# A change to a kernel

A Trainium2 kernel in raw Bass. Each change is traced through the code before it is run; then its result is given, and at the end why.

## The inputs

The reference program's inputs, by name, type and shape:

~~~text
L0_attn_hidden_states: float32 [2, 512, 512]
L0_attn_Wq: float32 [512, 4096]
L0_attn_bq: float32 [4096]
L0_attn_Wk: float32 [512, 4096]
L0_attn_bk: float32 [4096]
L0_attn_Wv: float32 [512, 4096]
L0_attn_bv: float32 [4096]
L0_attn_Wo: float32 [4096, 512]
L0_attn_bo: float32 [512]
L0_attn_gq: float32 [4096]
L0_attn_gk: float32 [4096]
L0_ffn_W_base: float32 [512, 512]
L0_ffn_b_base: float32 [512]
L0_ffn_W_gate: float32 [8, 512]
L0_ffn_W_thr: float32 [1, 512]
L0_ffn_b_thr: float32 [1]
L0_ffn_A: float32 [8, 16, 512]
L0_ffn_B: float32 [8, 512, 16]
~~~

## The kernel

This version passes the check below. Parts that the changes do not touch are left out, as marked.

~~~python
from contextlib import ExitStack
import concourse.bass as bass
from concourse import mybir
F32 = mybir.dt.float32
F32R = mybir.dt.float32r
F16 = mybir.dt.float16
ALU = mybir.AluOpType
ACT = mybir.ActivationFunctionType
AX = mybir.AxisListType
P = 128
def build(nc, x, w_qk, w_v, w_o, tables, bo, w_base, w_in, b_t, b_base, b_thr, out):
    NT = x.shape[0]
    D = x.shape[2]
    C = D // P
    HEADS = w_qk.shape[0]
    INNER = HEADS * P
    PAIRS = HEADS // 2
    TB = NT // 2
    S = TB * P
    TOK = NT * P
    E = 8
    R = P // E
    IN = P + E + 1
    WIDE = 2 * P
    LN_EPS, RMS_EPS = 1e-5, 1e-6
    SCORE_SCALE = float(P) ** -0.5
    assert C == TB == 4 and S == 512
    BY_BATCH = [(par, g) for b in range(2) for par in range(2) for g in (2 * b, 2 * b + 1)]
    q_k_scratch = nc.dram_tensor("q_k_scratch", [HEADS, P, 2, TOK], F32, kind="Internal").ap()
    with ExitStack() as ctx:
        def sb(name, shape, dt=F32, stack=ctx):
            return stack.enter_context(nc.sbuf_tensor(name, shape, dt))
        def sem(name):
            return ctx.enter_context(nc.semaphore(name))
        ps = ctx.enter_context(nc.psum_tensor("ps", [P, 8, 512], F32))
        SCORE, YB, VB, OB = 0, 4, 6, 7
        P_UP, V_DOWN = 2.0 ** 14, 2.0 ** -14
        X = (0, 1, 2, 3, 2, 3, 6, 7)
        Z = ((4, 5, 6, 7), (7, 2, 3, 6))
        HIDDEN = (2, 0)
        BASE = ((0, 1, 4, 5), (4, 5, 6, 7))
        HW = (6, 2)
        y = sb("y", [P, NT, D])
        xh = sb("xh", [P, C, TOK], F32R)
        xl = sb("xl", [P, C, TOK], F32R)
        ident = sb("ident", [P, P])
        ones = sb("ones", [P, P])
        tab = sb("tab", [P, 5, HEADS])
        wv_stage = sb("wv_stage", [P, C, 2 * P])
        wv_hi = sb("wv_hi", [P, 2, C, 2 * P], F32R)
        wv_lo = sb("wv_lo", [P, 2, C, 2 * P], F32R)
        wo_stage = sb("wo_stage", [P, 2, D])
        bt_hi = sb("bt_hi", [P, D], F32R)
        bt_lo = sb("bt_lo", [P, D], F32R)
        thr_bias = sb("thr_bias", [P, 1])
        stats = sb("stats", [P, 4, NT, 6])
        mv = sb("mv", [P, 4, NT, 2])
        var_eps = sb("var_eps", [P, 4, NT])
        rstd = sb("rstd", [P, 4, NT])
        nmr = sb("nmr", [P, 4, NT])
        sq_eps = sb("sq_eps", [P, 2 * NT])
        q_k_bias = sb("q_k_bias", [P, 2, 2])
        v_bias = sb("v_bias", [P, 2, 1])
        minus_half = sb("minus_half", [P, 2 * NT])
        rms = sb("rms", [P, 2 * NT])
        neg_max = sb("neg_max", [P, 2, TB])
        row_sum = sb("row_sum", [P, 2, TB])
        row_rec = sb("row_rec", [P, 2, TB])
        row_inv = sb("row_inv", [P, 2, TB])
        sb("step_to_128", [P, 24])
        with ExitStack() as a_only:
            wa_stage = sb("wa_stage", [P, 2, 2, C, P], F32, a_only)
            wa_hi = sb("wa_hi", [P, 2, 2, C, P], F32R, a_only)
            wa_lo = sb("wa_lo", [P, 2, 2, C, P], F32R, a_only)
            qk_out = sb("qk_out", [P, 2, 2, TOK], F32, a_only)
            squares = sb("squares", [P, 2, 2, TOK], F32, a_only)
            acc = sb("acc", [P, 2, TOK], F32, a_only)
        vh = sb("vh", [P, NT, 2 * P], F32R)
        vl = sb("vl", [P, NT, 2 * P], F32R)
        oth = sb("oth", [P, 2, TOK], F32R)
        otl = sb("otl", [P, 2, TOK], F32R)
        pth = sb("pth", [P, TB, S], F32R)
        ptl = sb("ptl", [P, TB, S], F32R)
        wo_hi = sb("wo_hi", [P, 2, 2, D], F32R)
        wo_lo = sb("wo_lo", [P, 2, 2, D], F32R)
        qk_in = sb("qk_in", [P, 4, 2, S])
        qk_hi = sb("qk_hi", [P, 2, 2, S], F32R)
        qk_lo = sb("qk_lo", [P, 2, 2, S], F32R)
        rms_row = sb("rms_row", [P, 2, TOK])
        z = sb("z", [P, TB, S])
        pair_q = sb("pair_q", [P, 2, TB, S], F16)
        pair_k = sb("pair_k", [P, 2, TB, TB, P], F16)
        def factors(b, w):
            return rms_row[:, w, b * S:(b + 1) * S]
        wb_hi = wv_hi[:, :, :, :].rearrange("p a c n -> p (a c n)").rearrange("p (c n) -> p c n", c=C)
        wb_lo = wv_lo[:, :, :, :].rearrange("p a c n -> p (a c n)").rearrange("p (c n) -> p c n", c=C)
        in_hi = wo_hi[:, 0].rearrange("p h n -> p (h n)")[:, 0:w_in.shape[1]]
        in_lo = wo_lo[:, 0].rearrange("p h n -> p (h n)")[:, 0:w_in.shape[1]]
        wb_stage = rms_row[:, :, :].rearrange("p w n -> p (w n)").rearrange("p (c n) -> p c n", c=C)
        in_stage = wo_stage[:, :, :].rearrange("p h n -> p (h n)")[:, 0:w_in.shape[1]]
        bt_stage = wv_stage[:, 2:4, :].rearrange("p a n -> p (a n)")
        last_pth = qk_hi[:, :, :, :].rearrange("p a w n -> p (a w) n")
        last_ptl = qk_lo[:, :, :, :].rearrange("p a w n -> p (a w) n")
        x_again = qk_in[:, :, :, :].rearrange("p a w n -> p (a w) n")
        hw = rms_row[:, 0, :].rearrange("p (b n) -> p b n", b=2)
        hw_hi, hw_lo = pth, ptl
        bb = wv_stage[:, 0:2, :].rearrange("p a n -> p (a n)")
        g_e = sb("g_e", [P, NT, E])
        g_p = ones[:, 0:NT * E].rearrange("p (t e) -> p t e", e=E)
        g_w = ones[:, NT * E:2 * NT * E].rearrange("p (t e) -> p t e", e=E)
        g_s = tab[:, 0:3, :].rearrange("p a h -> p (a h)")[:, 0:10 * NT].rearrange("p (k t) -> p k t", t=NT)
        x_loaded = [sem(f"x_loaded{t}") for t in range(NT)]
        tab_loaded = sem("tab_loaded")
        const_ready = sem("const_ready")
        stats_ready = sem("stats_ready")
        mv_ready = sem("mv_ready")
        chain = sem("chain")
        nmr_ready = sem("nmr_ready")
        var_ready = sem("var_ready")
        rstd_ready = sem("rstd_ready")
        x_normed = [sem("x_normed0"), sem("x_normed1")]
        x_turned = sem("x_turned")
        xh_ready = sem("xh_ready")
        xl_ready = sem("xl_ready")
        wa_loaded = [sem("wa_loaded0"), sem("wa_loaded1")]
        wa_hi_ready = sem("wa_hi_ready")
        wa_lo_ready = sem("wa_lo_ready")
        qk_product = sem("qk_product")
        bias_ready = sem("bias_ready")
        sq_ready = sem("sq_ready")
        qk_out_ready = sem("qk_out_ready")
        acc_ready = sem("acc_ready")
        stored = [sem("stored0"), sem("stored1")]
        col_sums = sem("col_sums")
        rms_ready = sem("rms_ready")
        diag_ready = sem("diag_ready")
        rms_spread = sem("rms_spread")
        rms_row_ready = sem("rms_row_ready")
        y_set = sem("y_set")
        wv_loaded = sem("wv_loaded")
        wo_loaded = sem("wo_loaded")
        wv_hi_ready = sem("wv_hi_ready")
        wv_lo_ready = sem("wv_lo_ready")
        wo_hi_ready = sem("wo_hi_ready")
        wo_lo_ready = sem("wo_lo_ready")
        qk_loaded = [sem(f"qk_loaded{s}") for s in range(4)]
        qk_scaled = sem("qk_scaled")
        qk_hi_ready = sem("qk_hi_ready")
        qk_lo_ready = sem("qk_lo_ready")
        scores_ready = sem("scores_ready")
        max_ready = sem("max_ready")
        exp_ready = sem("exp_ready")
        rec_ready = sem("rec_ready")
        inv_ready = sem("inv_ready")
        high_ready = sem("high_ready")
        low_ready = sem("low_ready")
        turn_begun = sem("turn_begun")
        high_turned = sem("high_turned")
        low_turned = sem("low_turned")
        pth_begun = sem("pth_begun")
        pth_ready = sem("pth_ready")
        ptl_ready = sem("ptl_ready")
        v_product = sem("v_product")
        vh_ready = sem("vh_ready")
        vl_ready = sem("vl_ready")
        y_product = sem("y_product")
        o_product = sem("o_product")
        oth_ready = sem("oth_ready")
        otl_ready = sem("otl_ready")
        y_added = sem("y_added")
        ffn_loaded = sem("ffn_loaded")
        ffn_hi_ready = sem("ffn_hi_ready")
        ffn_lo_ready = sem("ffn_lo_ready")
        bb_loaded = sem("bb_loaded")
        x_reloaded = sem("x_reloaded")
        y_normed = sem("y_normed")
        x_added = sem("x_added")
        z_ready = [sem("z_ready0"), sem("z_ready1")]
        z_turned = sem("z_turned")
        zh_ready = sem("zh_ready")
        zl_ready = sem("zl_ready")
        hidden_ready = sem("hidden_ready")
        gate_in = sem("gate_in")
        gate_exp = sem("gate_exp")
        hw_ready = sem("hw_ready")
        hw_turned = sem("hw_turned")
        hw_hi_ready = sem("hw_hi_ready")
        hw_lo_ready = sem("hw_lo_ready")
        ffn_product = sem("ffn_product")
        ffn_read = sem("ffn_read")
        ffn_normed = sem("ffn_normed")
        out_ready = [sem("out_ready0"), sem("out_ready1")]
        out_stored = sem("out_stored")
        def f32(ap):
            return ap.bitcast(F32)
        block = ctx.enter_context(nc.Block())
        @block.sync
        def _(sp):
            def load_wa(h, par):
                return sp.dma_start(wa_stage[:, par], w_qk[bass.ds(h, 1)].rearrange(
                    "a p w c n -> p (a w) c n")).then_inc(wa_loaded[par], 16)
            for t in range(TB):
                sp.dma_start(y[:, t, :], x[t]).then_inc(x_loaded[t], 16)
            load_wa(0, 0)
            load_wa(1, 1)
            sp.dma_start(tab[:, :, :], tables).then_inc(tab_loaded, 16)
            for t in range(TB, NT):
                sp.dma_start(y[:, t, :], x[t]).then_inc(x_loaded[t], 16)
            sp.dma_start(wv_stage[:, :, :], w_v[0]).then_inc(wv_loaded, 16)
            sp.dma_start(wo_stage[:, :, :], w_o[0]).then_inc(wo_loaded, 16)
            sp.wait_ge(x_turned, NT)
            for t in range(NT):
                sp.dma_start(y[:, t, :], bo).then_inc(y_set, 16)
            def phase_a(i, by_batch=False, last=False):
                for par in range(2):
                    if not last:
                        sp.wait_ge(wa_lo_ready, 2 * i + par + 1)
                        load_wa(2 * i + 2 + par, par)
                    sp.wait_ge(qk_out_ready, 8 * i + (6 + 2 * par if by_batch else 4 * par + 4))
                    sp.dma_start(q_k_scratch[bass.ds(2 * i + par, 1)].rearrange("a p w n -> p (a w) n"),
                                 qk_out[:, par]).then_inc(stored[par], 16)
            phase_a(0, by_batch=True)
            with sp.Fori(1, PAIRS - 1) as i:
                phase_a(i)
            def load_qk(pair, s):
                src = q_k_scratch[bass.ds(2 * pair + s % 2, 1), :, :, (s // 2) * S:(s // 2 + 1) * S]
                sp.dma_start(qk_in[:, s], src.rearrange("a p w n -> p (a w) n")).then_inc(qk_loaded[s], 16)
            sp.wait_ge(stored[0], 16 * (PAIRS - 1))
            sp.wait_ge(stored[1], 16 * (PAIRS - 1))
            for s in range(4):
                load_qk(0, s)
            sp.wait_ge(wv_lo_ready, 2)
            sp.dma_start(wv_stage[:, :, :], w_v[1]).then_inc(wv_loaded, 16)
            phase_a(PAIRS - 1, by_batch=True, last=True)
            sp.wait_ge(stored[0], 16 * PAIRS)
            sp.wait_ge(stored[1], 16 * PAIRS)
            def step(p, s, first=False, weights=True, more=True):
                n = 4 * p + s
                if more:
                    sp.wait_ge(qk_lo_ready, n + 1)
                    load_qk(p + 1, s)
                    if s == 1:
                        sp.wait_ge(wo_lo_ready, 2 * p + 2)
                        sp.dma_start(wo_stage[:, :, :], w_o[bass.ds(p + 1, 1)].rearrange(
                            "a p h n -> p (a h) n")).then_inc(wo_loaded, 16)
                    if s == 3 and weights:
                        sp.wait_ge(wv_lo_ready, 2 * p + 4)
                        sp.dma_start(wv_stage[:, :, :], w_v[bass.ds(p + 2, 1)].rearrange(
                            "a p c n -> p (a c) n")).then_inc(wv_loaded, 16)
                sp.wait_ge(high_ready, 4 * n + 4)
                if not (first and s == 0):
                    sp.wait_ge(pth_ready, n)
                sp.sem_inc(turn_begun, 1)
                sp.dma_start_transpose(pair_k[:, 0].rearrange("p i k q -> p (i k) q"),
                                       pair_q[:, 0].rearrange("p i k -> p (i k)")).then_inc(high_turned, 16)
                sp.wait_ge(low_ready, 4 * n + 4)
                if not (first and s == 0):
                    sp.wait_ge(ptl_ready, n)
                sp.sem_inc(turn_begun, 1)
                sp.dma_start_transpose(pair_k[:, 1].rearrange("p i k q -> p (i k) q"),
                                       pair_q[:, 1].rearrange("p i k -> p (i k)")).then_inc(low_turned, 16)
            for s in range(4):
                step(0, s, first=True)
            with sp.Fori(1, PAIRS - 2) as p:
                for s in range(4):
                    step(p, s)
            for s in range(4):
                step(PAIRS - 2, s, weights=False)
            step(PAIRS - 1, 0, more=False)
            step(PAIRS - 1, 1, more=False)
            sp.wait_ge(qk_scaled, 4 * PAIRS)
            sp.dma_start(wb_stage, w_base).then_inc(ffn_loaded, 16)
            sp.wait_ge(wo_lo_ready, 2 * PAIRS)
            sp.dma_start(in_stage, w_in).then_inc(ffn_loaded, 16)
            sp.wait_ge(wv_lo_ready, 2 * PAIRS)
            sp.dma_start(bt_stage, b_t).then_inc(ffn_loaded, 16)
# ... lines 277 to 288 left out
        def _(pool):
# ... lines 290 to 296 left out
            def inverse_root(dst, src, done):
                roots[0] += 1
                pool.wait_ge(var_ready, roots[0])
                pool.tensor_tensor(dst, src, minus_half[:, 0:src.shape[1]], ALU.pow).then_inc(done, 1)
            def ln_roots(stage, t, k):
                inverse_root(rstd[:, stage, t:t + k], var_eps[:, stage, t:t + k], rstd_ready)
# ... lines 303 to 306 left out
            def phase_a(i, first=False):
                for par in range(2):
                    h = 2 * i + par
                    pool.wait_ge(acc_ready, 2 * h + 4)
                    for w in range(2):
                        pool.wait_ge(sq_ready, 5 + 2 * par + w if first else 4 * h + 3 + w)
                        pool.tensor_tensor(acc[:, w, :], acc[:, w, :], squares[:, par, w, :],
                                           ALU.add).then_inc(acc_ready, 1)
            def split_weights(hi_ready, lo_ready, count, lo, stage, hi):
                pool.wait_ge(hi_ready, count)
                pool.tensor_tensor(lo, stage, f32(hi), ALU.subtract).then_inc(lo_ready, 1)
            def split_wv(pair, slot, c):
                split_weights(wv_hi_ready, wv_lo_ready, 2 * pair + c // 2 + 1,
                              wv_lo[:, slot, c:c + 2, :], wv_stage[:, c:c + 2, :], wv_hi[:, slot, c:c + 2, :])
            def split_wo(pair, slot, h):
                split_weights(wo_hi_ready, wo_lo_ready, 2 * pair + h + 1,
                              wo_lo[:, slot, h, :], wo_stage[:, h, :], wo_hi[:, slot, h, :])
# ... lines 324 to 328 left out
            def add_squares(pos):
                par, g = BY_BATCH[pos]
                w, cols = g % 2, slice(g // 2 * S, (g // 2 + 1) * S)
                pool.wait_ge(acc_ready, 2 * HEADS if pos < 2 else 2 * HEADS + pos - 1)
                pool.wait_ge(sq_ready, 8 * (PAIRS - 1) + pos + 1)
                pool.tensor_tensor(acc[:, w, cols], acc[:, w, cols], squares[:, par, w, cols],
                                   ALU.add).then_inc(acc_ready, 1)
            def rms_roots(b):
                cols = slice(NT * b, NT * b + NT)
                inverse_root(rms[:, cols], sq_eps[:, cols], rms_ready)
            def scale_qk(p, s):
                b = s // 2
                pool.wait_ge(qk_loaded[s], 16 * p + 16)
                pool.tensor_tensor(qk_in[:, s], qk_in[:, s], rms_row[:, :, b * S:(b + 1) * S],
                                   ALU.mult).then_inc(qk_scaled, 1)
            def low_qk(s, m):
                pool.wait_ge(qk_hi_ready, m + 1)
                pool.tensor_tensor(qk_lo[:, s % 2], qk_in[:, s], f32(qk_hi[:, s % 2]),
                                   ALU.subtract).then_inc(qk_lo_ready, 1)
            def prepare_qk(p, s, m):
                scale_qk(p, s)
                low_qk(s, m)
# ... lines 351 to 364 left out
            def high_pt(n, dst):
                pool.wait_ge(high_turned, 16 * n + 16)
                if dst is None:
                    pool.wait_ge(o_product, n)
                pool.sem_inc(pth_begun, 1)
                pool.tensor_copy((pth if dst is None else dst)[:, :, :].rearrange("p k (i q) -> p k i q", i=TB),
                                 pair_k[:, 0].rearrange("p i k q -> p k i q")).then_inc(pth_ready, 1)
            def step(p, s, par, turned=True, prepare=True, weights=True):
# ... lines 373 to 393 left out
            pool.wait_ge(high_turned, 16)
            pool.tensor_copy(pth[:, :, :].rearrange("p k (i q) -> p k i q", i=TB),
                             pair_k[:, 0].rearrange("p i k q -> p k i q")).then_inc(pth_ready, 1)
            low_qk(3, 3)
# ... lines 398 to 411 left out
            high_pt(4 * PAIRS - 2, None)
            high_pt(4 * PAIRS - 1, last_pth)
            pool.wait_ge(ffn_hi_ready, 3)
            pool.tensor_tensor(wb_lo, wb_stage, f32(wb_hi), ALU.subtract).then_inc(ffn_lo_ready, 1)
            pool.tensor_tensor(in_lo, in_stage, f32(in_hi), ALU.subtract).then_inc(ffn_lo_ready, 1)
            pool.tensor_tensor(bt_lo[:, :], bt_stage, f32(bt_hi[:, :]), ALU.subtract).then_inc(ffn_lo_ready, 1)
            def add_x(b):
                for t in range(TB * b + 1, TB * b + TB, 2):
                    pool.wait_ge(y_normed, t - b)
                    pool.tensor_tensor(y[:, t, :], y[:, t, :], x_again[:, t, :], ALU.add).then_inc(x_added, 1)
            def add_ffn(t):
                pool.wait_ge(ffn_normed, t + 1)
                pool.tensor_tensor(y[:, t, :], y[:, t, :], x_again[:, t, :], ALU.add).then_inc(out_ready[0], 1)
# ... lines 425 to 440 left out
        def _(act):
            def split_wa(par, count):
                act.wait_ge(wa_loaded[par], count)
                act.activation(wa_hi[:, par], wa_stage[:, par], ACT.Copy).then_inc(wa_hi_ready, 1)
            def norm_x(*tiles):
                for t in tiles:
                    act.wait_ge(nmr_ready, t // 2 + 1)
                    act.activation(y[:, t, :], y[:, t, :], ACT.Identity, bias=nmr[:, 0, t:t + 1],
                                   scale=rstd[:, 0, t:t + 1]).then_inc(x_normed[0], 1)
            def high_x(b):
                for t in range(TB * b, TB * b + TB):
                    act.wait_ge(x_turned, t + 1)
                    act.activation(xh[:, :, t * P:(t + 1) * P],
                                   ps[:, X[t], :].rearrange("p (c n) -> p c n", c=C), ACT.Copy).then_inc(xh_ready, 1)
# ... lines 455 to 461 left out
            def bias_columns(h, par):
                act.activation(q_k_bias[:, par, :], tab[:, 0:2, bass.ds(h, 1)].rearrange(
                    "p w a -> p (w a)"), ACT.Copy).then_inc(bias_ready, 1)
            def square(par, g, count):
                w, b = g % 2, g // 2
                act.wait_ge(qk_product, count)
                act.activation(squares[:, par, w, b * S:(b + 1) * S], ps[:, 4 * par + g, :],
                               ACT.Square, bias=q_k_bias[:, par, w:w + 1]).then_inc(sq_ready, 1)
# ... lines 470 to 478 left out
            def phase_a(i):
                for par in range(2):
                    split_wa(1 - par, 16 * (i + 1 + par))
                    bias_columns(2 * i + par, par)
                    act.wait_ge(bias_ready, 2 * i + par + 1)
                    act.wait_ge(acc_ready, 4 * i + 2 * par + 2)
                    for g in range(4):
                        square(par, g, 8 * i + 4 * par + g + 1)
            def split_wv(pair, slot, c):
                act.activation(wv_hi[:, slot, c:c + 2, :], wv_stage[:, c:c + 2, :],
                               ACT.Copy).then_inc(wv_hi_ready, 1)
            def split_wo(pair, slot, h):
                act.activation(wo_hi[:, slot, h, :], wo_stage[:, h, :], ACT.Copy).then_inc(wo_hi_ready, 1)
# ... lines 492 to 497 left out
            for pos, (par, g) in enumerate(BY_BATCH[0:7]):
# ... lines 499 to 502 left out
                square(par, g, 8 * (PAIRS - 1) + pos + 1)
            def evacuate_v(item, tile, bank):
                act.wait_ge(v_product, item)
                act.activation(vh[:, tile:tile + 2, :], ps[:, bank, :].rearrange("p (t n) -> p t n", t=2),
                               ACT.Copy, scale=V_DOWN).then_inc(vh_ready, 1)
            def prepare_qk(s, m):
                act.wait_ge(qk_scaled, m + 1)
                act.activation(qk_hi[:, s % 2], qk_in[:, s], ACT.Copy).then_inc(qk_hi_ready, 1)
            def spread(b, banks):
                for w in range(2):
                    act.wait_ge(rms_spread, 2 * b + w + 1)
                    act.activation(factors(b, w), ps[:, banks[w], :],
                                   ACT.Copy).then_inc(rms_row_ready, 1)
# ... lines 516 to 526 left out
            def evacuate_o(s, n, bank=OB):
                act.wait_ge(o_product, n + 1)
                sl, b = s % 2, s // 2
                act.activation(oth[:, sl, b * S:(b + 1) * S], ps[:, bank, :], ACT.Identity,
                               bias=v_bias[:, sl, :]).then_inc(oth_ready, 1)
            def exponentials(n, sl, i):
                act.wait_ge(max_ready, 4 * n + i + 1)
                act.activation(ps[:, SCORE + i, :], ps[:, SCORE + i, :], ACT.Exp, bias=neg_max[:, sl, i:i + 1],
                               accum_out=row_sum[:, sl, i:i + 1]).then_inc(exp_ready, 1)
            def high_halves(n, sl, i, first=False):
                if i == 0:
                    act.wait_ge(inv_ready, n + 1)
                    if not first:
                        act.wait_ge(high_turned, 16 * n)
                act.activation(pair_q[:, 0, i, :], ps[:, SCORE + i, :], ACT.Identity,
                               scale=row_inv[:, sl, i:i + 1]).then_inc(high_ready, 1)
            def v_bias_column(h, sl, n):
                act.activation(v_bias[:, sl, :], tab[:, 4, bass.ds(h, 1)], ACT.Copy).then_inc(bias_ready, 1)
                act.wait_ge(bias_ready, HEADS + n + 1)
# ... lines 546 to 562 left out
            def wo_part(pair, slot, h, used):
                def one():
                    act.wait_ge(wo_loaded, 16 * pair + 16)
                    if used is not None:
                        act.wait_ge(y_product, used)
                    split_wo(pair, slot, h)
                return one
            def wv_part(pair, slot, c):
                def one():
                    act.wait_ge(wv_loaded, 16 * pair + 16)
                    split_wv(pair, slot, c)
                return one
            def nothing():
                pass
            def first_wo():
                act.wait_ge(wo_loaded, 16)
                split_wo(0, 0, 0)
                split_wo(0, 0, 1)
            def pair_of_heads(p, par):
                step(p, 0, wo_part(p, par, 1, 8 * p - 8))
                step(p, 1, wv_part(p + 1, 1 - par, 0))
                step(p, 2, wv_part(p + 1, 1 - par, 2))
                step(p, 3, wo_part(p + 1, 1 - par, 0, 8 * p))
# ... lines 586 to 600 left out
            def ffn_weights():
                act.wait_ge(ffn_loaded, 16 * 4)
                act.activation(wb_hi, wb_stage, ACT.Copy).then_inc(ffn_hi_ready, 1)
                act.activation(bt_hi[:, :], bt_stage, ACT.Copy).then_inc(ffn_hi_ready, 1)
                act.wait_ge(y_product, 8 * PAIRS - 8)
                act.activation(in_hi, in_stage, ACT.Copy).then_inc(ffn_hi_ready, 1)
            def norm_y(b):
                act.wait_ge(nmr_ready, 5 + 2 * b)
                for t in range(TB * b + 1, TB * b + TB):
                    act.activation(y[:, t, :], y[:, t, :], ACT.Identity, bias=nmr[:, 1, t:t + 1],
                                   scale=rstd[:, 1, t:t + 1]).then_inc(y_normed, 1)
            def make_z(b):
                act.wait_ge(nmr_ready, 6 + 2 * b)
                for k in range(0, TB, 2):
                    t = TB * b + k
                    if b:
                        act.wait_ge(z_turned, k + 1)
                    act.activation(z[:, k, :], y[:, t, :], ACT.Identity, bias=nmr[:, 2, t:t + 1],
                                   scale=rstd[:, 2, t:t + 1]).then_inc(z_ready[0], 1)
            def high_z(b, tiles):
                for t in (TB * b + k for k in tiles):
                    act.wait_ge(z_turned, t + 1)
                    act.activation(xh[:, :, t * P:(t + 1) * P],
                                   ps[:, Z[b][t % TB], :].rearrange("p (c n) -> p c n", c=C),
                                   ACT.Copy).then_inc(zh_ready, 1)
            def gate_exps(b):
                gb = slice(TB * b, TB * b + TB)
                act.wait_ge(gate_in, 2 * b + 1)
                act.activation(g_e[:, gb, :], g_e[:, gb, :], ACT.Exp).then_inc(gate_exp, 1)
                act.wait_ge(gate_in, 2 * b + 2)
                act.activation(g_s[:, 1, gb], g_s[:, 0, gb], ACT.Exp, scale=-1.0).then_inc(gate_exp, 1)
            def high_hw(b):
                act.wait_ge(hw_turned, b + 1)
                act.activation(hw_hi[:, b, :], ps[:, HW[b], :], ACT.Copy).then_inc(hw_hi_ready, 1)
            def norm_ffn(t, count):
                act.wait_ge(nmr_ready, count)
                act.activation(x_again[:, t, :], x_again[:, t, :], ACT.Identity, bias=nmr[:, 3, t:t + 1],
                               scale=rstd[:, 3, t:t + 1]).then_inc(ffn_normed, 1)
            LAST = 4 * PAIRS - 1
# ... lines 640 to 658 left out
        def _(pe):
            def three(outp, lhs, rhs, first, last):
                pe.matmul(outp, lhs[0], rhs[0], start=first, stop=False)
                pe.matmul(outp, lhs[0], rhs[1], start=False, stop=False)
                return pe.matmul(outp, lhs[1], rhs[0], start=False, stop=last)
            pe.wait_ge(const_ready, 4)
            def turn_x(b):
                for t in range(TB * b, TB * b + TB):
                    pe.wait_ge(x_normed[t % 2], t // 2 + 1)
                    for c in range(C):
                        ins = pe.transpose(ps[:, X[t], c * P:(c + 1) * P], y[:, t, c * P:(c + 1) * P], ident[:, :])
                    ins.then_inc(x_turned, 1)
            def q_or_k(par, g):
                w, b = g % 2, g // 2
                cols = slice(b * S, (b + 1) * S)
                for c in range(C):
                    ins = three(ps[:, 4 * par + g, :], (wa_hi[:, par, w, c], wa_lo[:, par, w, c]),
                                (xh[:, c, cols], xl[:, c, cols]), c == 0, c == C - 1)
                ins.then_inc(qk_product, 1)
# ... lines 678 to 687 left out
            def phase_a(i):
                for par in range(2):
                    pe.wait_ge(wa_lo_ready, 2 * i + par + 1)
                    for g in range(4):
                        q_or_k(par, g)
            with pe.Fori(1, PAIRS - 1) as i:
                phase_a(i)
            def v_item(slot, tile, bank):
                for k in range(2):
                    cols = slice((tile + k) * P, (tile + k + 1) * P)
                    for c in range(C):
                        ins = three(ps[:, bank, 2 * P * k:2 * P * (k + 1)], (xh[:, c, cols], xl[:, c, cols]),
                                    (wv_hi[:, slot, c], wv_lo[:, slot, c]), c == 0, c == C - 1)
                ins.then_inc(v_product, 1)
            def column_sums(b, bank):
                for w in range(2):
                    for t in range(TB):
                        col = NT * b + TB * w + t
                        tok = slice((TB * b + t) * P, (TB * b + t + 1) * P)
                        ins = pe.matmul(ps[:, bank, col:col + 1], acc[:, w, tok], ones[:, 0:1],
                                        start=True, stop=True)
                ins.then_inc(col_sums, 1)
            def spread(b, banks):
                for w in range(2):
                    pe.wait_ge(diag_ready, 2 * b + w + 1)
                    pe.matmul(ps[:, banks[w], :], ones[:, :], factors(b, w),
                              start=True, stop=True).then_inc(rms_spread, 1)
# ... lines 715 to 733 left out
            pe.wait_ge(vl_ready, 1)
            def y_item(slot, tile, bank):
                cols = slice(tile * P, (tile + 1) * P)
                for h in range(2):
                    ins = three(ps[:, bank, :], (oth[:, h, cols], otl[:, h, cols]),
                                (wo_hi[:, slot, h, :], wo_lo[:, slot, h, :]), h == 0, h == 1)
                ins.then_inc(y_product, 1)
            def scores(n, sl, first=False):
                for i in range(TB):
                    if not first:
                        pe.wait_ge(low_ready, 4 * n - 3 + i)
                    rows = slice(i * P, (i + 1) * P)
                    three(ps[:, SCORE + i, :], (qk_hi[:, sl, 0, rows], qk_lo[:, sl, 0, rows]),
                          (qk_hi[:, sl, 1, :], qk_lo[:, sl, 1, :]), True, True).then_inc(scores_ready, 1)
            def attend(n, sl, b, bank=OB, turned=None):
                pe.wait_ge(pth_ready, n + 1)
                pe.wait_ge(ptl_ready, n + 1)
                high, low = turned or (pth, ptl)
                d = slice(sl * P, (sl + 1) * P)
                for k in range(TB):
                    ins = three(ps[:, bank, :], (vh[:, TB * b + k, d], vl[:, TB * b + k, d]),
                                (high[:, k, :], low[:, k, :]), k == 0, k == TB - 1)
                ins.then_inc(o_product, 1)
# ... lines 757 to 764 left out
            def values(p, s, par, n):
                pair, slot = (p + 1, 1 - par) if s == 3 else (p, par)
                pe.wait_ge(wv_lo_ready, 2 * pair + 2)
                pe.wait_ge(vl_ready, n + 1)
                v_item(slot, 2 * ((s + 1) % 4), VB)
            def step(p, s, par):
                n = 4 * p + s
                pe.wait_ge(qk_lo_ready, n + 1)
                scores(n, s % 2)
                values(p, s, par, n)
                rows(p, s, par, n)
                attend(n - 1, (s - 1) % 2, (s - 1) % 4 // 2)
# ... lines 777 to 805 left out
            N = 4 * PAIRS - 2
# ... lines 807 to 824 left out
            pe.wait_ge(y_added, 2 * N - 3)
            attend(N + 1, 1, 1, bank=VB, turned=(last_pth, last_ptl))
            pe.wait_ge(otl_ready, N + 2)
            pe.wait_ge(y_added, 2 * N)
            for t in range(TB):
                y_item(1, TB + t, SCORE + t)
            def turn_z(b, tiles):
                for k in tiles:
                    pe.wait_ge(z_ready[k % 2], 2 * b + k // 2 + 1)
                    for c in range(C):
                        ins = pe.transpose(ps[:, Z[b][k], c * P:(c + 1) * P],
                                           z[:, k, c * P:(c + 1) * P], ident[:, :])
                    ins.then_inc(z_turned, 1)
            def hidden(b):
                for k in range(TB):
                    t = TB * b + k
                    pe.wait_ge(zl_ready, t + 1)
                    cols = slice(t * P, (t + 1) * P)
                    half = slice(WIDE * (k % 2), WIDE * (k % 2 + 1))
                    for c in range(C):
                        rhs = slice(c * IN, c * IN + WIDE)
                        ins = three(ps[:, HIDDEN[b] + k // 2, half], (xh[:, c, cols], xl[:, c, cols]),
                                    (in_hi[:, rhs], in_lo[:, rhs]), c == 0, c == C - 1)
                ins.then_inc(hidden_ready, 1)
            def base(b, k, parts=range(C)):
                cols = slice((TB * b + k) * P, (TB * b + k + 1) * P)
                for c in parts:
                    three(ps[:, BASE[b][k], :], (xh[:, c, cols], xl[:, c, cols]),
                          (wb_hi[:, c, :], wb_lo[:, c, :]), c == 0, False)
            def turn_hw(b):
                pe.wait_ge(hw_ready, b + 1)
                for k in range(TB):
                    ins = pe.transpose(ps[:, HW[b], k * P:(k + 1) * P], hw[:, b, k * P:(k + 1) * P], ident[:, :])
                ins.then_inc(hw_turned, 1)
            def experts(b, k):
                pe.wait_ge(hw_lo_ready, b + 1)
                cols = slice(k * P, (k + 1) * P)
                three(ps[:, BASE[b][k], :], (hw_hi[:, b, cols], hw_lo[:, b, cols]), (bt_hi[:, :], bt_lo[:, :]),
                      False, True).then_inc(ffn_product, 1)
            turn_z(0, range(TB))
            pe.wait_ge(ffn_lo_ready, 3)
            pe.wait_ge(y_added, 2 * N + TB)
            hidden(0)
            for k in range(TB):
                base(0, k)
            turn_hw(0)
            turn_z(1, (0, 1, 2))
            for k in range(TB):
                experts(0, k)
            turn_z(1, (3,))
            pe.wait_ge(ffn_read, 2)
            hidden(1)
            pe.wait_ge(ffn_read, TB)
            for k in range(3):
                base(1, k)
            turn_hw(1)
            base(1, 3, range(C // 2))
            for k in range(3):
                experts(1, k)
            base(1, 3, range(C // 2, C))
            experts(1, 3)
        @block.vector
        def _(dve):
            links, measured, roots = [0], [0], [0]
            def link(ins):
                links[0] += 1
                ins.then_inc(chain, 1)
                dve.wait_ge(chain, links[0])
            def tile_stats(src, stage, t):
                dve.bn_stats(stats[:, stage, t, :], src[:, t, :]).then_inc(stats_ready, 1)
            def tile_moments(stage, t):
                measured[0] += 1
                dve.wait_ge(stats_ready, measured[0])
                dve.bn_aggr(mv[:, stage, t, :], stats[:, stage, t, :]).then_inc(mv_ready, 1)
            def moments(src, stage, tiles, before=None):
                for j, t in enumerate(tiles):
                    if before:
                        before(t)
                    tile_stats(src, stage, t)
                    if j:
                        tile_moments(stage, tiles[j - 1])
                tile_moments(stage, tiles[-1])
            def variances(stage, t, k):
                tiles = slice(t, t + k)
                dve.wait_ge(mv_ready, measured[0])
                dve.tensor_scalar(var_eps[:, stage, tiles], mv[:, stage, tiles, 1], LN_EPS, None,
                                  ALU.add).then_inc(var_ready, 1)
            def wait_roots():
                roots[0] += 1
                dve.wait_ge(rstd_ready, roots[0])
            def offsets(stage, t, k):
                tiles = slice(t, t + k)
                wait_roots()
                dve.scalar_tensor_tensor(out=nmr[:, stage, tiles], in0=mv[:, stage, tiles, 0], scalar=-1.0,
                                         in1=rstd[:, stage, tiles], op0=ALU.mult,
                                         op1=ALU.mult).then_inc(nmr_ready, 1)
            def low_wa(par):
                dve.tensor_tensor(wa_lo[:, par], wa_stage[:, par], f32(wa_hi[:, par]),
                                  ALU.subtract).then_inc(wa_lo_ready, 1)
            def norm_x(b):
                for t in (TB * b, TB * b + 2):
                    moments(y, 0, (t, t + 1), before=lambda t: dve.wait_ge(x_loaded[t], 16))
                    variances(0, t, 2)
                for t in (TB * b + 1, TB * b + 3):
                    offsets(0, t - 1, 2)
                    dve.tensor_scalar(y[:, t, :], y[:, t, :], mv[:, 0, t, 0:1], rstd[:, 0, t:t + 1],
                                      ALU.subtract, ALU.mult).then_inc(x_normed[1], 1)
            def low_x(b):
                for t in range(TB * b, TB * b + TB):
                    dve.wait_ge(xh_ready, t + 1)
                    cols = slice(t * P, (t + 1) * P)
                    dve.tensor_tensor(xl[:, :, cols], ps[:, X[t], :].rearrange("p (c n) -> p c n", c=C),
                                      f32(xh[:, :, cols]), ALU.subtract).then_inc(xl_ready, 1)
            norm_x(0)
            dve.wait_ge(wa_hi_ready, 1)
            low_wa(0)
            low_x(0)
            dve.wait_ge(wa_hi_ready, 2)
            low_wa(1)
            norm_x(1)
            dve.wait_ge(tab_loaded, 16)
            def store_qk(par, g, h, count):
                w, b = g % 2, g // 2
                dve.wait_ge(sq_ready, count)
                dve.tensor_scalar(qk_out[:, par, w, b * S:(b + 1) * S], ps[:, 4 * par + g, :],
                                  tab[:, w, bass.ds(h, 1)], tab[:, 2 + w, bass.ds(h, 1)],
                                  ALU.add, ALU.mult).then_inc(qk_out_ready, 1)
            for pos, (par, g) in enumerate(BY_BATCH):
                store_qk(par, g, par, pos + 1)
                if pos == 2:
                    low_x(1)
                if pos == 5:
                    dve.wait_ge(wa_hi_ready, 3)
                    low_wa(0)
            def phase_a(i):
                for par in range(2):
                    h = 2 * i + par
                    dve.wait_ge(wa_hi_ready, h + 2)
                    low_wa(1 - par)
                    dve.wait_ge(stored[par], 16 * i)
                    for g in range(4):
                        store_qk(par, g, h, 4 * h + g + 1)
            with dve.Fori(1, PAIRS - 1) as i:
                phase_a(i)
            def mean_squares(b, bank):
                cols = slice(NT * b, NT * b + NT)
                dve.wait_ge(col_sums, b + 1)
                dve.tensor_scalar(sq_eps[:, cols], ps[:, bank, cols], 1.0 / INNER, RMS_EPS,
                                  ALU.mult, ALU.add).then_inc(var_ready, 1)
            def diagonals(b):
                dve.wait_ge(rms_ready, b + 1)
                for w in range(2):
                    for k in range(TB):
                        col = NT * b + TB * w + k
                        ins = dve.tensor_scalar(factors(b, w)[:, k * P:(k + 1) * P], ident[:, :],
                                                rms[:, col:col + 1], 1.0 if w else SCORE_SCALE,
                                                ALU.mult, ALU.mult)
                    ins.then_inc(diag_ready, 1)
            dve.wait_ge(wa_hi_ready, HEADS)
            low_wa(1)
            for pos, (par, g) in enumerate(BY_BATCH):
                if pos == 0 or pos == 2:
                    dve.wait_ge(stored[par], 16 * (PAIRS - 1))
                store_qk(par, g, HEADS - 2 + par, 8 * (PAIRS - 1) + pos + 1)
                if pos == 4:
                    mean_squares(0, 0)
                    diagonals(0)
            def split_v(item, tile, bank):
                dve.wait_ge(vh_ready, item)
                dve.scalar_tensor_tensor(out=vl[:, tile:tile + 2, :],
                                         in0=ps[:, bank, :].rearrange("p (t n) -> p t n", t=2), scalar=V_DOWN,
                                         in1=f32(vh[:, tile:tile + 2, :]), op0=ALU.mult,
                                         op1=ALU.subtract).then_inc(vl_ready, 1)
            split_v(1, 0, 1)
            mean_squares(1, 2)
            diagonals(1)
            split_v(2, 2, OB)
            dve.wait_ge(y_set, 16 * NT)
            def add_y(count, tile, bank):
                dve.wait_ge(y_product, count)
                return dve.tensor_tensor(y[:, tile, :], y[:, tile, :], ps[:, bank, :], ALU.add)
            def evacuate_o(h, s, n, bank=OB):
                sl, b = s % 2, s // 2
                cols = slice(b * S, (b + 1) * S)
                dve.wait_ge(oth_ready, n + 1)
                dve.scalar_tensor_tensor(out=otl[:, sl, cols], in0=ps[:, bank, :],
                                         scalar=tab[:, 4, bass.ds(h, 1)], in1=f32(oth[:, sl, cols]),
                                         op0=ALU.add, op1=ALU.subtract).then_inc(otl_ready, 1)
            def maximum(n, sl, i):
                dve.wait_ge(scores_ready, 4 * n + i + 1)
                dve.tensor_reduce(neg_max[:, sl, i:i + 1], ps[:, SCORE + i, :], AX.X, ALU.max,
                                  negate=True).then_inc(max_ready, 1)
            def inverses(n, sl):
                dve.wait_ge(exp_ready, 4 * n + 4)
                dve.reciprocal(row_rec[:, sl, :], row_sum[:, sl, :]).then_inc(rec_ready, 1)
                dve.wait_ge(rec_ready, n + 1)
                dve.tensor_scalar(row_inv[:, sl, :], row_rec[:, sl, :], P_UP, None,
                                  ALU.mult).then_inc(inv_ready, 1)
            def low_halves(n, sl, i, first=False):
                dve.wait_ge(high_ready, 4 * n + i + 1)
                if i == 0 and not first:
                    dve.wait_ge(low_turned, 16 * n)
                dve.scalar_tensor_tensor(out=pair_q[:, 1, i, :], in0=ps[:, SCORE + i, :],
                                         scalar=row_inv[:, sl, i:i + 1],
                                         in1=pair_q[:, 0, i, :], op0=ALU.mult,
                                         op1=ALU.subtract).then_inc(low_ready, 1)
            def low_pt(n, dst=None):
                dve.wait_ge(low_turned, 16 * n + 16)
                dve.tensor_copy((ptl if dst is None else dst)[:, :, :].rearrange("p k (i q) -> p k i q", i=TB),
                                pair_k[:, 1].rearrange("p i k q -> p k i q")).then_inc(ptl_ready, 1)
            def add_rows(p, s, n):
                for k in range(2):
                    add_y(2 * n - 5 + k, 2 * ((s + 1) % 4) + k, YB + k).then_inc(y_added, 1)
            def step(p, s, first=False, turned=True, output=True, value=True, rows=True):
                n = 4 * p + s
                sl = s % 2
                for i in range(TB):
                    maximum(n, sl, i)
                    if i == 1 and output:
                        evacuate_o(2 * p + sl if s >= 2 else 2 * p - 2 + sl, (s - 2) % 4, n - 2)
                inverses(n, sl)
                if turned:
                    low_pt(n - 1)
                for i in range(TB):
                    low_halves(n, sl, i, first)
                if value:
                    split_v(n + 2, 2 * ((s + 1) % 4), VB)
                if rows:
                    add_rows(p, s, n)
            step(0, 0, first=True, turned=False, output=False, value=False, rows=False)
            step(0, 1, output=False, rows=False)
            step(0, 2, rows=False)
            step(0, 3)
            for s in range(4):
                step(1, s)
            with dve.Fori(2, PAIRS - 1) as p:
                for s in range(4):
                    step(p, s)
            step(PAIRS - 1, 0)
            step(PAIRS - 1, 1)
            def add_x(t):
                if t % 2:
                    dve.wait_ge(x_added, t // 2 + 1)
                else:
                    if t % TB:
                        dve.wait_ge(y_normed, t - t // TB)
                    else:
                        link(dve.tensor_scalar(y[:, t, :], y[:, t, :], mv[:, 1, t, 0:1], rstd[:, 1, t:t + 1],
                                               ALU.subtract, ALU.mult))
                    dve.wait_ge(x_reloaded, 16 * NT)
                    link(dve.tensor_tensor(y[:, t, :], y[:, t, :], x_again[:, t, :], ALU.add))
            def make_z(b):
                for k in range(1, TB, 2):
                    t = TB * b + k
                    if b:
                        dve.wait_ge(z_turned, k + 1)
                    dve.tensor_scalar(z[:, k, :], y[:, t, :], mv[:, 2, t, 0:1], rstd[:, 2, t:t + 1],
                                      ALU.subtract, ALU.mult).then_inc(z_ready[1], 1)
            def low_z(k, b):
                t = TB * b + k
                dve.wait_ge(zh_ready, t + 1)
                cols = slice(t * P, (t + 1) * P)
                dve.tensor_tensor(xl[:, :, cols], ps[:, Z[b][k], :].rearrange("p (c n) -> p c n", c=C),
                                  f32(xh[:, :, cols]), ALU.subtract).then_inc(zl_ready, 1)
            def both(b):
                return ps[:, HIDDEN[b]:HIDDEN[b] + 2, :].rearrange("p j (i n) -> p (j i) n", n=WIDE)
            def over_experts(b, k):
                return g_s[:, k, TB * b:TB * b + TB].unsqueeze(2).broadcast_to([P, TB, E])
            def gate_arguments(b):
                gb = slice(TB * b, TB * b + TB)
                dve.wait_ge(hidden_ready, b + 1)
                link(dve.tensor_reduce(g_s[:, 2, gb], both(b)[:, :, P:P + E], AX.X, ALU.max))
                dve.tensor_tensor(g_e[:, gb, :], both(b)[:, :, P:P + E], over_experts(b, 2),
                                  ALU.subtract).then_inc(gate_in, 1)
                dve.tensor_scalar(g_s[:, 0, gb], both(b)[:, :, P + E], thr_bias[:, 0:1], None,
                                  ALU.add).then_inc(gate_in, 1)
            def gates(b):
                gb = slice(TB * b, TB * b + TB)
                dve.wait_ge(gate_exp, 2 * b + 2)
                dve.tensor_scalar(g_s[:, 5, gb], g_s[:, 1, gb], 8.0, 8.0, ALU.mult, ALU.add)
                link(dve.tensor_reduce(g_s[:, 3, gb], g_e[:, gb, :], AX.X, ALU.add))
                dve.reciprocal(g_s[:, 6, gb], g_s[:, 5, gb])
                link(dve.reciprocal(g_s[:, 4, gb], g_s[:, 3, gb]))
                link(dve.tensor_tensor(g_p[:, gb, :], g_e[:, gb, :], over_experts(b, 4), ALU.mult))
                link(dve.tensor_tensor(g_w[:, gb, :], g_p[:, gb, :], over_experts(b, 6), ALU.subtract))
                link(dve.tensor_scalar(g_p[:, gb, :], g_w[:, gb, :], 0.0, 2.0, ALU.max, ALU.mult))
                link(dve.tensor_reduce(g_s[:, 7, gb], g_p[:, gb, :], AX.X, ALU.add))
                link(dve.tensor_scalar(g_s[:, 8, gb], g_s[:, 7, gb], 0.0, None, ALU.is_equal))
                link(dve.scalar_tensor_tensor(out=g_s[:, 9, gb], in0=g_s[:, 7, gb], scalar=0.5,
                                              in1=g_s[:, 8, gb], op0=ALU.mult, op1=ALU.add))
                link(dve.reciprocal(g_s[:, 7, gb], g_s[:, 9, gb]))
                link(dve.tensor_tensor(g_w[:, gb, :], g_p[:, gb, :], over_experts(b, 7), ALU.mult))
                dve.tensor_tensor(hw[:, b, :].rearrange("p (t e r) -> p t e r", e=E, r=R),
                                  both(b)[:, :, 0:P].rearrange("p t (e r) -> p t e r", r=R),
                                  g_w[:, gb, :].unsqueeze(3).broadcast_to([P, TB, E, R]),
                                  ALU.mult).then_inc(hw_ready, 1)
            def low_hw(b):
                dve.wait_ge(hw_hi_ready, b + 1)
                dve.tensor_tensor(hw_lo[:, b, :], ps[:, HW[b], :], f32(hw_hi[:, b, :]),
                                  ALU.subtract).then_inc(hw_lo_ready, 1)
            def add_bias(t):
                dve.wait_ge(ffn_product, t + 1)
                return dve.tensor_tensor(x_again[:, t, :], ps[:, BASE[t // TB][t % TB], :], bb, ALU.add)
            def add_ffn(t):
                dve.wait_ge(ffn_normed, t + 1)
                dve.tensor_tensor(y[:, t, :], y[:, t, :], x_again[:, t, :], ALU.add).then_inc(out_ready[1], 1)
            N = 4 * PAIRS - 2
            step(PAIRS - 1, 2, rows=False)
            for i in range(TB):
                maximum(N + 1, 1, i)
                if i == 1:
                    evacuate_o(HEADS - 1, 1, N - 1)
            inverses(N + 1, 1)
            low_pt(N)
            for i in range(TB):
                low_halves(N + 1, 1, i)
            added = 2 * N - 6
            for tile, bank in ((6, YB), (7, YB + 1), (0, VB), (1, SCORE), (2, SCORE + 1), (3, SCORE + 2)):
                added += 1
                add_y(added, tile, bank).then_inc(y_added, 1)
            dve.wait_ge(y_added, added - 3)
            tile_stats(y, 1, 0)
            low_pt(N + 1, last_ptl)
            dve.wait_ge(y_added, added)
            for t in range(1, TB):
                tile_stats(y, 1, t)
            for t in range(TB):
                tile_moments(1, t)
            variances(1, 0, TB)
            evacuate_o(HEADS - 2, 2, N)
            evacuate_o(HEADS - 1, 3, N + 1, bank=VB)
            offsets(1, 0, TB)
            moments(y, 2, (0, 2, 1, 3), before=add_x)
            variances(2, 0, TB)
            for t in range(TB, TB + 2):
                add_y(added + t - TB + 1, t, SCORE + t - TB).then_inc(y_added, 1)
            offsets(2, 0, TB)
            make_z(0)
            for t in range(TB + 2, NT):
                add_y(added + t - TB + 1, t, SCORE + t - TB).then_inc(y_added, 1)
            dve.wait_ge(y_added, added + TB)
            moments(y, 1, range(TB, NT), before=lambda t: low_z(t - TB, 0))
# ... lines 1167 to 1200 left out
            dve.scalar_tensor_tensor(out=y[:, t, :], in0=x_again[:, t, :], scalar=rstd[:, 3, t:t + 1],
                                     in1=y[:, t, :], op0=ALU.mult, op1=ALU.add).then_inc(out_ready[1], 1)
def kernel(L0_attn_hidden_states, L0_attn_Wq, L0_attn_bq, L0_attn_Wk, L0_attn_bk, L0_attn_Wv, L0_attn_bv,
           L0_attn_Wo, L0_attn_bo, L0_attn_gq, L0_attn_gk, L0_ffn_W_base, L0_ffn_b_base, L0_ffn_W_gate,
# ... lines 1205 to 1209 left out
    D, C = x.shape[-1], x.shape[-1] // P
    inner = L0_attn_Wq.shape[1]
    heads = inner // P
    def by_head(w, n):
        return np.asarray(w).reshape(C, P, inner // n, n).transpose(2, 1, 0, 3)
    def chunks(w):
        return np.asarray(w).reshape(C, P, -1).transpose(1, 0, 2)
    def columns(v):
        return np.asarray(v).reshape(heads, P).T
    def on_all(v):
        return np.broadcast_to(np.asarray(v), (P, v.shape[0]))
# ... lines 1221 to 1240 left out
    aps = [nc.dram_tensor(name, a.shape, mybir.dt.from_np(a.dtype), kind="ExternalInput").ap()
           for name, a in arrays.items()]
    out = nc.dram_tensor("out", arrays["x"].shape, F32, kind="ExternalOutput").ap()
# ... lines 1244 to 1247 left out
~~~

## The check

Each version is built for the chip and then run in the instruction-level simulator with its race detector on. The run must end, and the outputs must be finite and agree with the reference within bounds. A version can fail by a data race, a semaphore race, a deadlock, NaN or inf, wrong values, a read of memory that it has not written, or a refusal by the build. The simulator fills memory that was never written with NaN and refuses most reads of bytes that still belong to an earlier tile.

## Change 1, to the kernel above

~~~diff
--- before.py
+++ after.py
@@ -75,12 +75,12 @@
             qk_out = sb("qk_out", [P, 2, 2, TOK], F32, a_only)
             squares = sb("squares", [P, 2, 2, TOK], F32, a_only)
             acc = sb("acc", [P, 2, TOK], F32, a_only)
-        vh = sb("vh", [P, NT, 2 * P], F32R)
-        vl = sb("vl", [P, NT, 2 * P], F32R)
+        vh = sb("vh", [P, NT, 4 * P], F16)[:, :, 0:2*P]
+        vl = sb("vl", [P, NT, 4 * P], F16)[:, :, 0:2*P]
         oth = sb("oth", [P, 2, TOK], F32R)
         otl = sb("otl", [P, 2, TOK], F32R)
-        pth = sb("pth", [P, TB, S], F32R)
-        ptl = sb("ptl", [P, TB, S], F32R)
+        pth0 = sb("pth", [P, TB, 2*S], F16); pth=pth0[:,:,0:S]
+        ptl0 = sb("ptl", [P, TB, 2*S], F16); ptl=ptl0[:,:,0:S]
         wo_hi = sb("wo_hi", [P, 2, 2, D], F32R)
         wo_lo = sb("wo_lo", [P, 2, 2, D], F32R)
         qk_in = sb("qk_in", [P, 4, 2, S])
@@ -99,11 +99,11 @@
         wb_stage = rms_row[:, :, :].rearrange("p w n -> p (w n)").rearrange("p (c n) -> p c n", c=C)
         in_stage = wo_stage[:, :, :].rearrange("p h n -> p (h n)")[:, 0:w_in.shape[1]]
         bt_stage = wv_stage[:, 2:4, :].rearrange("p a n -> p (a n)")
-        last_pth = qk_hi[:, :, :, :].rearrange("p a w n -> p (a w) n")
-        last_ptl = qk_lo[:, :, :, :].rearrange("p a w n -> p (a w) n")
+        last_pth = pth0[:,:,S:2*S]
+        last_ptl = ptl0[:,:,S:2*S]
         x_again = qk_in[:, :, :, :].rearrange("p a w n -> p (a w) n")
         hw = rms_row[:, 0, :].rearrange("p (b n) -> p b n", b=2)
-        hw_hi, hw_lo = pth, ptl
+        hw_hi, hw_lo = oth[:,:,0:S], otl[:,:,0:S]
         bb = wv_stage[:, 0:2, :].rearrange("p a n -> p (a n)")
         g_e = sb("g_e", [P, NT, E])
         g_p = ones[:, 0:NT * E].rearrange("p (t e) -> p t e", e=E)
@@ -993,7 +993,7 @@
                 dve.wait_ge(vh_ready, item)
                 dve.scalar_tensor_tensor(out=vl[:, tile:tile + 2, :],
                                          in0=ps[:, bank, :].rearrange("p (t n) -> p t n", t=2), scalar=V_DOWN,
-                                         in1=f32(vh[:, tile:tile + 2, :]), op0=ALU.mult,
+                                         in1=vh[:, tile:tile + 2, :], op0=ALU.mult,
                                          op1=ALU.subtract).then_inc(vl_ready, 1)
             split_v(1, 0, 1)
             mean_squares(1, 2)
~~~

### Trace

1. The diff, in order.
- `vh`, `vl`: from `[P, NT, 2*P]` F32R to a `[:, :, 0:2*P]` view of `[P, NT, 4*P]` F16.
- `pth`, `ptl`: from `[P, TB, S]` F32R to the first half of each row of `pth0`, `ptl0`, `[P, TB, 2*S]` F16.
- `last_pth`, `last_ptl`: from views of `qk_hi`, `qk_lo` to the second halves of `pth0`, `ptl0`.
- `hw_hi`, `hw_lo`: from `pth`, `ptl` to `oth[:,:,0:S]`, `otl[:,:,0:S]`, F32R.
- `split_v`: `in1=f32(vh[...])` becomes `in1=vh[...]`.
No semaphore or PSUM bank changes.

2. Space. `vh` was 8 x 256 x 4 = 8192 bytes per partition and is now 8 x 512 x 2 = 8192. `pth` was 4 x 512 x 4 = 8192 and is now 4 x 1024 x 2 = 8192. All later addresses stay where they were, so the overlay with the `a_only` buffers is unchanged. The new `vh` rows keep a pitch of 1024 bytes and use the first 512. The footprint is a subset of the old one.

3. Do the operands of `attend` remain a legal pair? `three(ps[:, bank, :], (vh[...], vl[...]), (high[:, k, :], low[:, k, :]), ...)` takes F16 stationary `[P, 128]` and F16 moving `[P, 512]`, with fp32 results in one bank. Both sides changed together. In the last call `turned=(last_pth, last_ptl)` is F16 too. The old case had F32R on both sides, so no mixed pair appears. `f32()` on an F16 view would be wrong in shape, and the diff removes it in `split_v`. The other printed users of a bitcast are `low_hw`, whose `hw_hi` is now a view of F32R `oth`, and `evacuate_o` on `oth`. Both are legal.

4. The writers of `pth`. `high_pt` copies `pair_k[:, 0]`, F16, to `pth` through `.rearrange("p k (i q) -> p k i q", i=TB)`. Splitting the last, contiguous dimension of 512 into 4 x 128 works on the strided view, whose row step of 1024 is in `k`. `low_pt` does the same on VectorE, SBUF to SBUF. The values are exact, since source and destination are both F16. Nothing is lost in P: with `P_UP = 2.0 ** 14` its largest value is 16384, within fp16.

5. `last_pth` at n = 4*PAIRS-1. GpSimd writes `pth0[:, :, S:2*S]` after `high_turned` reaches 16n+16. PE may still be reading `pth0[:, :, 0:S]` for attend N. The byte ranges are disjoint in every row: 0 to 1023 against 1024 to 2047. PE then reads after `pe.wait_ge(pth_ready, n + 1)` and `ptl_ready`. Nothing else uses the second half, so this is looser than the old overlay on `qk_hi`. It closes.

6. Could `hw_hi` in `oth` overwrite something live? `high_hw(0)` writes `oth[:, 0, 0:512]` after `hw_turned` >= 1. PE issues `turn_hw(0)` after `pe.wait_ge(y_added, 2 * N + TB)`, and `hw_ready` comes from VectorE after `hidden_ready`. The last output rows, tiles 4 to 7, read `oth[:, h, 512:1024]`; tiles 0 to 3 were read earlier. Each y_item is answered by an `add_y` that increments `y_added`, so all reads of `oth` and `otl` precede the new write. VectorE's own reads of `oth` in `evacuate_o` precede `otl_ready`, which PE waits for before those items.

7. For b = 1, `high_hw(1)` writes `oth[:, 1, 0:512]`, while `experts(0, k)` reads slot 0. These are disjoint. `experts` waits `hw_lo_ready` >= b+1, and `low_hw` waits `hw_hi_ready` >= b+1, so both halves are present. The matmul pairs F32R `hw_hi` with F32R `bt_hi`. The shapes `[P, 2, 512]` match. It closes.

8. `split_v` after the change: `in0` is PSUM fp32, `in1` is F16 in SBUF, output F16 in SBUF. Only one PSUM tensor input is used, and the ALU works in fp32, as the Trainium skill states of VectorE. `dve.wait_ge(vh_ready, item)` still orders it. The operation is legal and ordered.

9. Does F16 hold what `vh` receives? `evacuate_v` writes `ps * V_DOWN` with `V_DOWN = 2.0 ** -14`. The smallest normal fp16 is exactly 2^-14, and below it the spacing is fixed at 2^-24. For V = 1 the stored value is 2^-14; for |V| < 1 every value is subnormal. The spacing stays 2^-24 up to 2^-13, which is |V| < 2. In units of V, the step is 2^-24 x 2^14 = 2^-10.

10. Does `vl` restore the lost bits? Its input is V x 2^-14 - vh, at most half a step, 2^-25. The smallest nonzero fp16 is 2^-24, and anything up to 2^-25 rounds to 0. So for |V| < 2 `vl` is zero throughout. Example: V = 0.3004 gives 307.61 steps, stored as 308; the residual of -0.39 step becomes 0. The value used is 0.30078, off by 3.8e-4. The low product adds nothing, so the split no longer splits. Even for |V| between 2 and 4 the low half is resolved only to 2^-24, and the same floor of error, 2^-11 in V, remains. With F32R the exponent range made the scale of 2^-14 harmless, so the pair kept its low bits.

11. How much reaches the output? The error in V is up to 4.9e-4, about 2.8e-4 rms. For V of size 0.5, that is about 6e-4 relative. Averaging over 512 keys shrinks error and signal alike when both are uncorrelated. The projection with `w_o` keeps the ratio, and `norm_y` rescales the attention result to unit variance, so a relative error of some 5e-4 enters x + LN(y). Over 1024 x 512 elements the extremes are several times that. P is still carried in two F16 halves and every product of split pairs is done in `three`, so the accuracy around it is far finer. The bounds of the check are not given in numbers, so the excess is likely, not certain.

12. Is there an amplifier in the gate? `g_w = g_p - g_s[6]`, with the threshold 1/(8 + 8e^-s) below 1/8. The largest of 8 probabilities is at least 1/8, so at least one expert stays above it and the normalisation does not jump. The gate passes the error on smoothly. No NaN arises: subnormals and zeros are finite.

13. The left-out lines of `kernel`, `rows` and the `step` bodies on Pool and ACT hold no printed fact against steps 3 to 8; nothing is claimed of them.

14. Weighing. Memory, ordering and space close. The one fault is numeric: `vh` sits in the fp16 subnormal range and `vl` rounds to zero, so V keeps only steps of 2^-10 in a kernel built for near-fp32 accuracy. The forecast is finite values outside the bounds. The remaining chance of a pass lies with loose bounds.

Verdict before the run: it gives wrong values (chance of passing: 36 in 100).

### Result

The version passed the check.

## Why change 1 passed

A near version failed with a data race:

~~~text
RaceCondition: Single-core race (core 0)
WRITE(qk_in) without proper synchronization with prior op READ(squares) which is Pool instruction #74, but this WRITE is only synchronized with Pool instructions through #71. The current op is SDMA packets on HWDGE queue of SP (qSPDynamicHW) engines 0,1,2,3,4,5,6,7,8,9,10,11,12,13,14,15 (#81 on engine 0).
Prior Instruction I-469 :  PL TensorTensor wait:S[sq_ready]>=R[Pool_tmp_466] out=[dt.float32@acc_set:[[2048, 128], [1, 1024]]] in=[dt.float32@acc_set:[[2048, 128], [1, 1024]], dt.float32@squares_set+2048:[[4096, 128], [1, 1024]]] op=AluOpType.add  update:S[acc_ready]++1
[cut]
~~~

From that version to this one:

~~~diff
--- before.py
+++ after.py
@@ -76,10 +76,10 @@
             squares = sb("squares", [P, 2, 2, TOK], F32, a_only)
             acc = sb("acc", [P, 2, TOK], F32, a_only)
-        vh = sb("vh", [P, NT, 2 * P], F16)
-        vl = sb("vl", [P, NT, 2 * P], F16)
+        vh = sb("vh", [P, NT, 4 * P], F16)[:, :, 0:2*P]
+        vl = sb("vl", [P, NT, 4 * P], F16)[:, :, 0:2*P]
         oth = sb("oth", [P, 2, TOK], F32R)
         otl = sb("otl", [P, 2, TOK], F32R)
-        pth = sb("pth", [P, TB, S], F16)
-        ptl = sb("ptl", [P, TB, S], F16)
+        pth0 = sb("pth", [P, TB, 2*S], F16); pth=pth0[:,:,0:S]
+        ptl0 = sb("ptl", [P, TB, 2*S], F16); ptl=ptl0[:,:,0:S]
         wo_hi = sb("wo_hi", [P, 2, 2, D], F32R)
         wo_lo = sb("wo_lo", [P, 2, 2, D], F32R)
@@ -100,9 +100,9 @@
         in_stage = wo_stage[:, :, :].rearrange("p h n -> p (h n)")[:, 0:w_in.shape[1]]
         bt_stage = wv_stage[:, 2:4, :].rearrange("p a n -> p (a n)")
-        last_pth = sb("lph",[P,TB,S],F16)
-        last_ptl = sb("lpl",[P,TB,S],F16)
+        last_pth = pth0[:,:,S:2*S]
+        last_ptl = ptl0[:,:,S:2*S]
         x_again = qk_in[:, :, :, :].rearrange("p a w n -> p (a w) n")
         hw = rms_row[:, 0, :].rearrange("p (b n) -> p b n", b=2)
-        hw_hi=sb("hwh",[P,2,S],F32R); hw_lo=sb("hwl",[P,2,S],F32R)
+        hw_hi, hw_lo = oth[:,:,0:S], otl[:,:,0:S]
         bb = wv_stage[:, 0:2, :].rearrange("p a n -> p (a n)")
         g_e = sb("g_e", [P, NT, E])
~~~

The riskiest place is the boundary between the closed `a_only` stack and `qk_in`. Counted from the start of `wa_stage`, per partition, `squares` occupies bytes 40960 to 57343 and `acc` ends at 65536. Eight 8192-byte buffers from `vh` to `wo_lo` put `qk_in` exactly at 65536. The padding to `4 * P` and `2*S` in F16 keeps those sizes.

In the near version `vh`, `vl`, `pth` and `ptl` take 4096 bytes each, so `qk_in` starts at 49152. The message names `squares_set+2048` fp32 elements, which is `squares[:, 1, 0]`, bytes 49152 to 53247. The write is likely `load_qk(0, 0)`, whose slot covers those bytes.

Directly before it, SP waits only for `stored[0]` and `stored[1]`. These order the DMA's reads of `qk_out`, not Pool's `squares` add, which increments `acc_ready`. The passing layout needs no such wait. The rule, from the message, is that a write over bytes an engine reads needs an ordering with that read. The sizes come from the code.

The moved names also close. `last_pth` uses bytes 1024 to 2047 of each row. `hw_hi` reuses `oth` after `pe.wait_ge(y_added, 2 * N + TB)`. The check accepted the coarser V; the chip is not run.

The trace in hindsight. Step 11 went wrong. It turned a V error of at most 2^-11 into a likely failure while admitting that the bounds are not given. The arithmetic of steps 9 and 10 recounts correctly: with `V_DOWN = 2.0 ** -14` the fp16 step is 2^-10 in V, and `vl` rounds to zero for |V| < 2. "Built for near-fp32 accuracy" in step 14 was inferred from `three`, not from a tolerance. The printed code gave an error near 5e-4 with no bound to exceed, which supports doubt, not a forecast of wrong values.

Step 2 had the right fact, unchanged later addresses, but did not form the 65536 boundary or name `load_qk` against `squares`. Step 3 is false where it calls `low_hw` and `evacuate_o` the other printed users of a bitcast: `low_wa`, `low_x`, `low_qk`, `low_z`, `split_weights` and the Pool splits of the last weights use `f32()` too. Their operands stay F32R, so its conclusion holds.

Step 12 closed too easily. `link(dve.reciprocal(g_s[:, 7, gb], g_s[:, 9, gb]))` divides by a sum that can be small when the probabilities are near the threshold, so the gate can amplify an error. The check did not show harm from it.

To carry over. When buffers that overlay a closed stack change dtype, add up the bytes to see whether a later DMA target slides onto the old buffers, and whether its waits cover their readers. Do not forecast wrong values from a rounding error when the bound is unknown.
